# A change to a kernel

A Trainium2 kernel in Tile. Each change is traced through the code before it is run; then its result is given, and at the end why.

## The inputs

The reference program's inputs, by name, type and shape:

~~~text
L0_attn_hidden_states: float32 [4, 256, 256]
L0_attn_w_qkv: float32 [768, 256]
L0_attn_q_norm_w: float32 [256]
L0_attn_k_norm_w: float32 [256]
L0_attn_w_o: float32 [256, 256]
L0_ffn_w_up_q: int32 [1024, 256]
L0_ffn_w_up_scale: float32 [1024, 4]
L0_ffn_b_up: float32 [1024]
L0_ffn_w_up_lora_a: float32 [256, 16]
L0_ffn_w_up_lora_b: float32 [16, 1024]
L0_ffn_w_down_q: int32 [256, 1024]
L0_ffn_w_down_scale: float32 [256, 16]
L0_ffn_b_down: float32 [256]
L0_ffn_w_down_lora_a: float32 [1024, 16]
L0_ffn_w_down_lora_b: float32 [16, 256]
L1_attn_W_xproj: float32 [160, 256]
L1_attn_b_xproj: float32 [160]
L1_attn_W_dt: float32 [256, 128]
L1_attn_b_dt: float32 [256]
L1_attn_A_log: float32 [256, 16]
L1_ffn_ln1_w: float32 [256]
L1_ffn_ln2_w: float32 [256]
L1_ffn_Wq: float32 [256, 4096]
L1_ffn_Wk: float32 [256, 512]
L1_ffn_Wv: float32 [256, 512]
L1_ffn_Wo: float32 [4096, 256]
L1_ffn_Wr: float32 [256, 32]
L1_ffn_expert_bias: float32 [32]
L1_ffn_Wg: float32 [32, 256, 128]
L1_ffn_Wu: float32 [32, 256, 128]
L1_ffn_Wd: float32 [32, 128, 256]
L1_ffn_Wsg: float32 [256, 128]
L1_ffn_Wsu: float32 [256, 128]
L1_ffn_Wsd: float32 [128, 256]
~~~

## The kernel

This version passes the check below. Parts that the changes do not touch are left out, as marked.

~~~python
import math
from contextlib import ExitStack
import concourse.bass as bass
from concourse import mybir
from concourse.masks import make_identity
from concourse._compat import with_exitstack
F32 = mybir.dt.float32
I32 = mybir.dt.int32
BF16 = mybir.dt.bfloat16
AF = mybir.ActivationFunctionType
ALU = mybir.AluOpType
AX = mybir.AxisListType
SYNC = mybir.DependencyInfo(mybir.DependencyClass.Sync, mybir.DependencyReason.DATA)
P = 128
B = 4
S = 256
D = 256
ORDER = mybir.DependencyInfo(mybir.DependencyClass.NoSync, mybir.DependencyReason.SCHED_ONLY)
NT = B * S // P
BIG = 1e30
TINY = 2.0**-24
NH0 = 16
HD0 = 16
FF = 1024
DR = 128
NS = 16
NH = 32
KVH = 4
HD = 128
NE = 32
TOPK = 8
CAP = B * S
FEWEST = B * S * TOPK // P
TILES = FEWEST + NE - 1
STEP = 4
ROW = D + NE + 1
SUMS = 3
PAIRS = NH // 2
OPEN_AT = 22
@with_exitstack
def block_kernel(ctx: ExitStack, tc, out, a):
    nc = tc.nc
    V, A, G, T = nc.vector, nc.scalar, nc.gpsimd, nc.tensor
    const = ctx.enter_context(tc.tile_pool(name="const", bufs=1, side="left"))
    stat = ctx.enter_context(tc.tile_pool(name="stat", bufs=4, side="left"))
    l1w = ctx.enter_context(tc.tile_pool(name="l1w", bufs=1, side="left"))
    gen = ctx.enter_context(tc.tile_pool(name="gen", bufs=8, side="left"))
    dram = ctx.enter_context(tc.tile_pool(name="dram", bufs=1, space=bass.MemoryType.DRAM))
    psum = ctx.enter_context(tc.tile_pool(name="psum", bufs=2, space=bass.MemoryType.PSUM))
    def ps(name, tag="w"):
        return psum.tile([P, 512], F32, tag=tag, name=name, bufs=5 if tag == "w" else 3)
    def g2(name, dtype=F32):
        return gen.tile([P, 512], dtype, tag="g2", name=name)
    def halves(t):
        return t.rearrange("p (t d) -> p t d", t=2)
    def load(pool, src, shape, name, dtype=F32, bufs=None):
        t = pool.tile(shape, dtype, tag=name, name=name, bufs=bufs)
        nc.sync.dma_start(out=t, in_=src)
        return t
    A.preload_act_table_set("natural_log_exp_and_others")
    x = const.tile([P, NT, D], F32, tag="x", name="x")
    x_dram = a["x"].rearrange("(t p) d -> p t d", p=P)
    def load_x(b):
        nc.sync.dma_start(out=x[:, 2 * b : 2 * b + 2, :], in_=x_dram[:, 2 * b : 2 * b + 2, :])
    load_x(0)
    early = ExitStack()
    l0w = early.enter_context(tc.tile_pool(name="l0w", bufs=1, side="right"))
    wqkv = load(l0w, a["wqkvT"].rearrange("(c p) n -> p c n", p=P), [P, 2, 3 * D], "wqkv")
    rc0 = load(l0w, a["rope0c"].rearrange("p (t k d) -> p t k d", t=2, k=2), [P, 2, 2, HD0], "rc0")
    rs0 = load(l0w, a["rope0s"].rearrange("p (t k d) -> p t k d", t=2, k=2), [P, 2, 2, HD0], "rs0")
    qkw = load(l0w, a["qkw"].partition_broadcast(P), [P, 2 * D], "qkw")
    wo0 = load(l0w, a["woT"].rearrange("(c p) n -> p c n", p=P), [P, 2, D], "wo0")
    ident = const.tile([P, P], F32, tag="ident", name="ident")
    make_identity(nc, ident)
    masks = const.tile([P, 4 * P], F32, tag="masks", name="masks")
    G.memset(masks, 0.0)
    for c in (1, 3):
        G.affine_select(
            out=masks[:, c * P : (c + 1) * P], in_=masks[:, c * P : (c + 1) * P],
            pattern=[[-1, P]], compare_op=ALU.is_ge, fill=BIG, base=0, channel_multiplier=1,
        )
    G.affine_select(
        out=masks[:, 2 * P : 3 * P], in_=masks[:, 2 * P : 3 * P],
        pattern=[[1, P]], compare_op=ALU.is_gt, fill=BIG, base=0, channel_multiplier=-1,
    )
    mask_first = masks[:, P : 2 * P]
    mask_window = masks[:, 2 * P : 4 * P]
    mask_causal = masks[:, 0 : 2 * P]
    ones16 = const.tile([P, P], BF16, tag="ones16", name="ones16")
    before16 = const.tile([P, P], BF16, tag="before16", name="before16")
    G.memset(ones16, 1.0)
    G.memset(before16, 1.0)
    G.affine_select(
        out=before16, in_=before16, pattern=[[1, P]], compare_op=ALU.is_gt, fill=0.0,
        base=0, channel_multiplier=-1,
    )
    part = const.tile([P, 1], F32, tag="part", name="part")
    parti = const.tile([P, 1], I32, tag="parti", name="parti")
    G.iota(parti, pattern=[[0, 1]], base=0, channel_multiplier=1)
    G.tensor_copy(part, parti)
    enum = const.tile([P, NE], F32, tag="enum", name="enum")
    enumi = const.tile([P, NE], I32, tag="enumi", name="enumi")
    G.iota(enumi, pattern=[[1, NE]], base=0, channel_multiplier=0)
    G.tensor_copy(enum, enumi)
    base1 = const.tile([P, NE], F32, tag="base1", name="base1")
    V.tensor_scalar(base1, enum, float(CAP), 1.0, ALU.mult, ALU.add)
    ones_ne = const.tile([P, NE], F32, tag="ones_ne", name="ones_ne")
    V.memset(ones_ne, 1.0)
    chosen = const.tile([P, NE], F32, tag="chosen", name="chosen")
    V.memset(chosen, 0.0)
    slots = dram.tile([NE * CAP, ROW], F32, tag="slots", name="slots")
    sums = [dram.tile([CAP + P, D], F32, tag=f"sum{j}", name=f"sum{j}") for j in range(SUMS)]
    def rsqrt(ve, n, name):
        y = stat.tile([P, n], F32, tag=f"rsq_y{n}", name=f"{name}_y")
        t = stat.tile([P, n], F32, tag=f"rsq_t{n}", name=f"{name}_t")
        r = stat.tile([P, n], F32, tag=f"rsq_r{n}", name=f"{name}_r")
        A.activation(t, ve, AF.Ln)
        A.activation(y, t, AF.Exp, scale=-0.5)
        V.tensor_tensor(t, y, y, ALU.mult)
        V.tensor_tensor(t, t, ve, ALU.mult)
        V.tensor_scalar(t, t, -0.5, 1.5, ALU.mult, ALU.add)
        V.tensor_tensor(r, y, t, ALU.mult)
        return r
    def layer_norm(dst, src, name):
        st = stat.tile([P, 2, 6], F32, tag="ln_st", name=f"{name}_st")
        mv = stat.tile([P, 2, 2], F32, tag="ln_mv", name=f"{name}_mv")
        ve = stat.tile([P, 2], F32, tag="ln_ve", name=f"{name}_ve")
        for t in range(2):
            V.bn_stats(st[:, t, :], src[:, t, :])
            V.bn_aggr(mv[:, t, :], st[:, t, :])
        V.tensor_scalar(ve, mv[:, :, 1], 1e-5, None, ALU.add)
        r = rsqrt(ve, 2, name)
        for t in range(2):
            V.tensor_scalar(
                dst[:, t, :], src[:, t, :], mv[:, t, 0:1], r[:, t : t + 1], ALU.subtract, ALU.mult
            )
    def rms_scale(src, eps, name):
        ss = stat.tile([P, 2], F32, tag="rms_ss", name=f"{name}_ss")
        ve = stat.tile([P, 2], F32, tag="rms_ve", name=f"{name}_ve")
        junk = g2(f"{name}_junk")
        for t in range(2):
            A.activation(junk[:, 0:D], src[:, t, :], AF.Square, accum_out=ss[:, t : t + 1])
        V.tensor_scalar(ve, ss, 1.0 / D, eps, ALU.mult, ALU.add)
        return rsqrt(ve, 2, name)
    def transposed(src, name):
        pt = halves(ps(name))
        for t in range(2):
            for c in range(2):
                T.transpose(
                    pt[:, c, t * P : (t + 1) * P], src[:, t, c * P : (c + 1) * P], ident
                )
        return pt
    def rows(b):
        return x[:, 2 * b : 2 * b + 2, :]
    w_up = l0w.tile([P, 2, FF], F32, tag="w_up", name="w_up")
    w_dn = l0w.tile([P, FF // P, D], F32, tag="w_dn", name="w_dn")
    def dequantise(deq):
        up_a = load(deq, a["upaT"], [16, D], "up_a")
        up_b = load(deq, a["upb"], [16, FF], "up_b")
        dn_a = load(deq, a["dnaT"], [16, FF], "dn_a")
        dn_b = load(deq, a["dnb"], [16, D], "dn_b")
        dnq = a["dnq"].rearrange("(c p) d -> p c d", p=P)
        dns = a["dns"].rearrange("(c j) d -> j c d", j=2)
        for c in range(2):
            for h in range(2):
                cols = slice(h * 512, (h + 1) * 512)
                q, s = g2(f"upq{c}_{h}", I32), g2(f"ups{c}_{h}")
                nc.sync.dma_start(out=q, in_=a["upq"][c * P : (c + 1) * P, cols])
                for j in range(2):
                    nc.sync.dma_start(
                        out=s[j * 64 : (j + 1) * 64, :],
                        in_=a["ups"][2 * c + j, cols].partition_broadcast(64),
                    )
                V.scalar_tensor_tensor(s, q, -7.5, s, ALU.add, ALU.mult)
                pl = ps(f"lora_up{c}_{h}")
                T.matmul(pl, up_a[:, c * P : (c + 1) * P], up_b[:, cols], start=True, stop=True)
                V.tensor_tensor(w_up[:, c, cols], s, pl, ALU.add)
                yield
        for k in range(4):
            q, s = halves(g2(f"dnq{k}", I32)), halves(g2(f"dns{k}"))
            nc.sync.dma_start(out=q, in_=dnq[:, 2 * k : 2 * k + 2, :])
            for j in range(2):
                nc.sync.dma_start(
                    out=s[j * 64 : (j + 1) * 64, :, :],
                    in_=dns[j][2 * k : 2 * k + 2, :].partition_broadcast(64),
                )
            V.scalar_tensor_tensor(s, q, -7.5, s, ALU.add, ALU.mult)
            pl = halves(ps(f"lora_dn{k}"))
            for i in range(2):
                r = 2 * k + i
                T.matmul(pl[:, i, :], dn_a[:, r * P : (r + 1) * P], dn_b, start=True, stop=True)
            V.tensor_tensor(w_dn[:, 2 * k : 2 * k + 2, :], s, pl, ALU.add)
            yield
    l0 = early.enter_context(tc.tile_pool(name="l0", bufs=1, side="right"))
    def l0_project(b, seq):
        xn = halves(g2(f"l0_xn{b}"))
        layer_norm(xn, rows(b), f"l0_ln{b}")
        pT = transposed(xn, f"l0_pT{b}")
        xT = halves(g2(f"l0_xT{b}"))
        A.copy(xT, pT)
        v_sb = l0.tile([P, 2, D], F32, tag="v", name=f"l0_v{b}", bufs=2)
        qT = [l0.tile([P, S], F32, tag="qkT", name=f"l0_qT{b}_{j}", bufs=11) for j in range(4)]
        kT = [l0.tile([P, S], F32, tag="qkT", name=f"l0_kT{b}_{j}", bufs=11) for j in range(4)]
        for t in range(2):
            tok = slice(t * P, (t + 1) * P)
            pqk = ps(f"l0_pqk{b}_{t}")
            pv = ps(f"l0_pv{b}_{t}")[:, :D]
            for c in range(2):
                T.matmul(pqk, xT[:, c, tok], wqkv[:, c, 0 : 2 * D], start=c == 0, stop=c == 1)
            for c in range(2):
                T.matmul(pv, xT[:, c, tok], wqkv[:, c, 2 * D :], start=c == 0, stop=c == 1)
            A.copy(v_sb[:, t, :], pv)
            r = rms_scale(halves(pqk), 1e-6, f"l0_rms{b}_{t}")
            yield
            qn = g2(f"l0_qn{b}_{t}").rearrange("p (k h d) -> p k h d", k=2, h=NH0)
            qf = qn.rearrange("p k h d -> p k (h d)")
            for k in range(2):
                V.scalar_tensor_tensor(
                    qf[:, k, :], pqk[:, k * D : (k + 1) * D], r[:, k : k + 1],
                    qkw[:, k * D : (k + 1) * D], ALU.mult, ALU.mult,
                )
            t1 = g2(f"l0_t1{b}_{t}").rearrange("p (k h d) -> p k h d", k=2, h=NH0)
            t2 = g2(f"l0_t2{b}_{t}").rearrange("p (k h d) -> p k h d", k=2, h=NH0)
            half = HD0 // 2
            def table(tab, lo, n):
                return tab[:, t, :, lo : lo + n].unsqueeze(2).to_broadcast([P, 2, NH0, n])
            V.tensor_tensor(t1, qn, table(rc0, 0, HD0), ALU.mult)
            V.tensor_tensor(t2[:, :, :, 0:half], qn[:, :, :, half:], table(rs0, 0, half), ALU.mult)
            V.tensor_tensor(
                t2[:, :, :, half:], qn[:, :, :, 0:half], table(rs0, half, half), ALU.mult
            )
            for k, dst in ((0, qT), (1, kT)):
                pad = pads[k]
                G.tensor_tensor(pad[:, :, 0:HD0], t1[:, k], t2[:, k], ALU.add)
                ptr = ps(f"l0_ptr{b}_{t}_{k}").rearrange("p (j t) -> p j t", j=4)
                src = pad.rearrange("p (j h) d -> p j (h d)", j=4)
                for j in range(4):
                    T.transpose(ptr[:, j, :], src[:, j, :], ident)
                for j in range(4):
                    if k == 0:
                        V.tensor_copy(dst[j][:, tok], ptr[:, j, :])
                    else:
                        A.copy(dst[j][:, tok], ptr[:, j, :])
            yield
        low = l0.tile([P, NH0, 2], F32, tag="low", name=f"l0_low{b}", bufs=2)
        den = l0.tile([P, 2, NH0], F32, tag="den", name=f"l0_den{b}", bufs=2)
        av = ps(f"l0_av{b}", "acc").rearrange("p (t h d) -> p t h d", t=2, h=NH0)
        seq.update(qT=qT, kT=kT, v=v_sb, low=low, den=den, av=av)
    def l0_softmax(b, h, seq):
        low, den = seq["low"], seq["den"]
        j, r0 = h // 4, 32 * (h % 4)
        part = slice(r0, r0 + HD0)
        qT, kT = seq["qT"][j], seq["kT"][j]
        sc = ps(f"l0_sc{b}_{h}")
        T.matmul(sc[:, 0:P], qT[part, 0:P], kT[part, 0:P], start=True, stop=True)
        T.matmul(sc[:, P : 3 * P], qT[part, P:S], kT[part, :], start=True, stop=True)
        pr = l0.tile([P, 3 * P], F32, tag="pr", name=f"l0_pr{b}_{h}", bufs=3)
        for t, cols, mask in ((0, slice(0, P), mask_first), (1, slice(P, 3 * P), mask_window)):
            V.tensor_tensor_reduce(
                pr[:, cols], sc[:, cols], mask, 1.0, 3.0e38,
                ALU.add, ALU.min, low[:, h, t : t + 1],
            )
            A.activation(
                pr[:, cols], pr[:, cols], AF.Exp, scale=-1.0,
                bias=low[:, h, t : t + 1], accum_out=den[:, t, h : h + 1],
            )
        return pr
    def l0_flip(b, h, pr):
        ptr = ps(f"l0_ppt{b}_{h}")
        for i in range(3):
            T.transpose(ptr[:, i * P : (i + 1) * P], pr[:, i * P : (i + 1) * P], ident)
        prT = l0.tile([P, 3 * P], F32, tag="prT", name=f"l0_prT{b}_{h}", bufs=2)
        if h % 2 == 0:
            V.tensor_copy(prT, ptr[:, : 3 * P])
        else:
            A.copy(prT, ptr[:, : 3 * P])
        return prT
    def l0_values(b, h, seq, prT):
        v_sb, av = seq["v"], seq["av"]
        hc = slice(h * HD0, (h + 1) * HD0)
        T.matmul(av[:, 0, h, :], prT[:, 0:P], v_sb[:, 0, hc], start=True, stop=True)
        T.matmul(av[:, 1, h, :], prT[:, P : 2 * P], v_sb[:, 0, hc], start=True, stop=False)
        T.matmul(av[:, 1, h, :], prT[:, 2 * P :], v_sb[:, 1, hc], start=False, stop=True)
    def l0_close(b, seq):
        rden = stat.tile([P, 2, NH0], F32, tag="rden", name=f"l0_rden{b}")
        V.reciprocal(rden, seq["den"])
        o = halves(g2(f"l0_o{b}"))
        V.tensor_tensor(
            o.rearrange("p t (h d) -> p t h d", h=NH0), seq["av"],
            rden.unsqueeze(3).to_broadcast([P, 2, NH0, HD0]), ALU.mult,
        )
        pT = transposed(o, f"l0_poT{b}")
        oT = halves(g2(f"l0_oT{b}"))
        A.copy(oT, pT)
        po = halves(ps(f"l0_po{b}"))
        for t in range(2):
            for c in range(2):
                T.matmul(
                    po[:, t, :], oT[:, c, t * P : (t + 1) * P], wo0[:, c, :],
                    start=c == 0, stop=c == 1,
                )
        V.tensor_tensor(rows(b), rows(b), po, ALU.add)
    def l0_attention(b):
        seq = {}
        yield from l0_project(b, seq)
        prs, prTs = {}, {}
        for h in range(NH0 + 3):
            if h < NH0:
                prs[h] = l0_softmax(b, h, seq)
            if 0 <= h - 2 < NH0:
                prTs[h - 2] = l0_flip(b, h - 2, prs.pop(h - 2))
            if h >= 3:
                l0_values(b, h - 3, seq, prTs.pop(h - 3))
            yield
        l0_close(b, seq)
    def feed_forward(b):
        xn = halves(g2(f"ff_xn{b}"))
        layer_norm(xn, rows(b), f"ff_ln{b}")
        pT = transposed(xn, f"ff_pT{b}")
        xT = halves(g2(f"ff_xT{b}"))
        A.copy(xT, pT)
        G.tensor_tensor(rows(b), rows(b), b_dn.unsqueeze(1).to_broadcast([P, 2, D]), ALU.add)
        yield
        pd = halves(ps(f"ff_pd{b}", "acc"))
        NF = FF // P
        for f2 in range(NF // 2):
            pu = halves(ps(f"ff_pu{b}_{f2}"))
            hT = halves(l0.tile([P, 2 * S], F32, tag="hT", name=f"ff_hT{b}_{f2}", bufs=2))
            for i in range(2):
                f = 2 * f2 + i
                for c in range(2):
                    T.matmul(
                        pu[:, i, :], w_up[:, c, f * P : (f + 1) * P], xT[:, c, :],
                        start=c == 0, stop=c == 1,
                    )
            for i in range(2):
                f = 2 * f2 + i
                A.activation(hT[:, i, :], pu[:, i, :], AF.Relu, bias=b_up[:, f : f + 1])
            for i in range(2):
                f = 2 * f2 + i
                for t in range(2):
                    T.matmul(
                        pd[:, t, :], hT[:, i, t * P : (t + 1) * P], w_dn[:, f, :],
                        start=f == 0 and t == 0, stop=f == NF - 1 and t == 1,
                        skip_group_check=True,
                    )
            yield
        V.tensor_tensor(rows(b), rows(b), pd, ALU.add)
    def scan(b):
        xn = halves(g2(f"sm_xn{b}"))
        layer_norm(xn, rows(b), f"sm_ln{b}")
        pT = transposed(xn, f"sm_pT{b}")
        xT = halves(g2(f"sm_xT{b}"))
        A.copy(xT, pT)
        pr = ps(f"sm_pr{b}")
        for c in range(2):
            T.matmul(pr[:, 0:S], wx[:, c, 0:DR], xT[:, c, :], start=c == 0, stop=c == 1)
        for c in range(2):
            T.matmul(pr[:96, S:], wx[:, c, DR:], xT[:, c, :], start=c == 0, stop=c == 1)
        dr = g2(f"sm_dr{b}")[:, 0:S]
        A.activation(dr, pr[:, 0:S], AF.Identity, bias=bx1)
        bcf = g2(f"sm_bcf{b}")
        A.activation(bcf[:96, 0:S], pr[:96, S:], AF.Identity, bias=bx2)
        bc = sw.tile([96, S], BF16, tag="bc", name=f"sm_bc{b}", bufs=2)
        V.tensor_copy(bc, bcf[:96, 0:S])
# ... lines 366 to 371 left out
        dt = halves(sw.tile([P, 2 * S], F32, tag="dt", name=f"sm_dt{b}"))
        u = halves(sw.tile([P, 2 * S], F32, tag="u", name=f"sm_u{b}"))
# ... lines 374 to 381 left out
        A.activation(e, e, AF.Exp, scale=-1.0)
# ... lines 383 to 391 left out
        y = ps(f"sm_y{b}", "acc")
        for n in range(NS):
# ... lines 394 to 405 left out
            w = sw.tile([P, 2, S], F32, tag="w", name=f"sm_w{b}_{n}", bufs=2)
            V.tensor_tensor(w, u, pbc[:, 0:1, :].to_broadcast([P, 2, S]), ALU.mult)
            hs = sw.tile([P, 2, S], F32, tag="hs", name=f"sm_h{b}_{n}", bufs=2)
# ... lines 409 to 412 left out
            hc = sw.tile([P, 2, S], F32, tag="hc", name=f"sm_hc{b}_{n}", bufs=2)
# ... lines 414 to 418 left out
        py = halves(ps(f"sm_py{b}"))
# ... lines 420 to 425 left out
    def rope(src, which, name):
# ... lines 427 to 429 left out
        t1 = halves(l1.tile([P, 2 * S], F32, tag="t", name=f"{name}_t1", bufs=3))[:, :n, :]
        t2 = halves(l1.tile([P, 2 * S], F32, tag="t", name=f"{name}_t2", bufs=3))[:, :n, :]
        dst = l1.tile([P, n, S], F32, tag=f"rot{n}", name=f"{name}_rot", bufs=2)
# ... lines 433 to 440 left out
    def open1(b):
        xn = l1.tile([P, 2, D], F32, tag="xn", name=f"at_xn{b}", bufs=2)
# ... lines 443 to 447 left out
        pT = transposed(hn, f"at_pT{b}")
        hT = l1.tile([P, 2, S], F32, tag="hT", name=f"at_hT{b}", bufs=2)
        for c in range(2):
            A.activation(hT[:, c, :], pT[:, c, :], AF.Copy, scale=ln1[:, c : c + 1])
        v_sb = l1.tile([P, 2, KVH * HD], F32, tag="v", name=f"at_v{b}", bufs=2)
# ... lines 453 to 460 left out
    def keys(b, g, hT):
        pk = ps(f"at_pk{b}_{g}")[:, :S].unsqueeze(1)
        for c in range(2):
            T.matmul(
                pk[:, 0, :], wk[:, c, g * HD : (g + 1) * HD], hT[:, c, :],
                start=c == 0, stop=c == 1,
            )
        return rope(pk, 1, f"at_k{b}_{g}")
    wq_dram = a["Wq"].rearrange("(c p) n -> p c n", p=P)
    wo_dram = a["Wo"].rearrange("(h p) n -> p h n", p=P)
    def queries(b, h0, hT):
        wq = l1.tile([P, 2, 2 * HD], F32, tag="wq", name=f"at_wq{b}_{h0}", bufs=3)
        nc.sync.dma_start(out=wq, in_=wq_dram[:, :, h0 * HD : (h0 + 2) * HD])
        pq = halves(ps(f"at_pq{b}_{h0}"))
        for i in range(2):
            for c in range(2):
                T.matmul(
                    pq[:, i, :], wq[:, c, i * HD : (i + 1) * HD], hT[:, c, :],
                    start=c == 0, stop=c == 1,
                )
        return rope(pq, 0, f"at_q{b}_{h0}")
    def outputs(b, h0):
        wo = l1.tile([P, 2, D], F32, tag="wo", name=f"at_wo{b}_{h0}", bufs=4)
        nc.sync.dma_start(out=wo, in_=wo_dram[:, h0 : h0 + 2, :])
        return wo
    scaled = []
    def softmax1(b, h0, qT, kT):
        nm = f"{b}_{h0}"
        low = stat.tile([P, 4], F32, tag="at_low", name=f"at_low{nm}")
        den = stat.tile([P, 4], F32, tag="at_den", name=f"at_den{nm}")
        rden = stat.tile([P, 4], F32, tag="at_rden", name=f"at_rden{nm}")
        prs = []
        spans = ((0, slice(0, P), mask_first), (1, slice(P, 3 * P), mask_causal))
        for i in range(2):
# ... lines 495 to 497 left out
            pr = l1.tile([P, 3 * P], F32, tag="pr", name=f"at_pr{nm}_{i}", bufs=5)
# ... lines 499 to 522 left out
    def flip1(b, h0, prs):
# ... lines 524 to 533 left out
        pT0 = l1.tile([P, 2, S], F32, tag="pT0", name=f"at_pT0{nm}", bufs=2)
        pT1 = l1.tile([P, 2, P], F32, tag="pT1", name=f"at_pT1{nm}", bufs=2)
# ... lines 536 to 538 left out
    def values1(b, h0, v_sb, pT):
        nm, g = f"{b}_{h0}", h0 // (NH // KVH)
        cols = slice(g * HD, (g + 1) * HD)
        pav = halves(ps(f"at_pav{nm}"))
        T.matmul(pav, v_sb[:, 0, cols], pT[0], start=True, stop=False)
        T.matmul(pav[:, :, P:], v_sb[:, 1, cols], pT[1], start=False, stop=True)
        oT = l1.tile([P, 2, S], F32, tag="oT", name=f"at_oT{nm}", bufs=2)
        A.copy(oT, pav)
        return oT
    def project1(h0, po, oT, wo):
        for i in range(2):
            for t in range(2):
                T.matmul(
                    po[:, t, :], oT[:, i, t * P : (t + 1) * P], wo[:, i, :],
                    start=h0 + i == 0 and t == 0, stop=h0 + i == NH - 1 and t == 1,
                    skip_group_check=True,
                )
    def zeros():
        fills = [slots[e * CAP : (e + 1) * CAP, :] for e in range(NE)]
        fills += [t[:, :] for t in sums]
        for i, dst in enumerate(fills):
            n = dst.shape[0] // P
            z = l1w.tile([P, ROW], F32, tag="zero", name=f"zero{i}")
            G.memset(z, 0.0)
            nc.sync.dma_start(
                out=dst.rearrange("(p k) d -> p k d", k=n),
                in_=z[:, 0 : dst.shape[1]].unsqueeze(1).to_broadcast([P, n, dst.shape[1]]),
            )
            yield
    def close1(b, xn, po):
# ... lines 569 to 571 left out
        row = l1w.tile([P, 2, ROW], F32, tag="row", name=f"mo_row{b}", bufs=2)
# ... lines 573 to 577 left out
        pT = transposed(row, f"mo_pT{b}")
# ... lines 579 to 581 left out
    NTL = TILES + 1
    def plan():
        c16 = stat.tile([P, NE], BF16, tag="mo_chosen16", name="plan_c16", bufs=1)
        V.tensor_copy(c16, chosen)
        pc = ps("plan_pc")[:, 0:NE]
        T.matmul(pc, ones16, c16, start=True, stop=True)
        def small(name, n=NE, dtype=F32):
            return end[0].tile([P, n], dtype, tag=f"plan_{name}", name=f"plan_{name}", bufs=1)
        count, tiles, cum, junk = small("count"), small("tiles"), small("cum"), small("junk")
        ti = small("ti", dtype=I32)
        ex, one, live = small("ex", 1), small("one"), small("live", 1)
# ... lines 593 to 615 left out
        pv = ps("plan_pv")[:, 0 : 3 * NTL].rearrange("p (q i) -> p q i", q=3)
# ... lines 617 to 621 left out
        which = end[0].tile([P, NTL], F32, tag="which", name="which", bufs=1)
        V.tensor_copy(which, pv[:, 1, :])
        arm = end[0].tile([1, 1], I32, tag="arm", name="arm", bufs=1)
        V.tensor_scalar(arm, total[0:1], float(STEP - 1 - FEWEST), None, ALU.add)
        V.tensor_scalar(arm, arm, STEP.bit_length() - 1, None, ALU.arith_shift_right)
        regs = end[0].tile([1, 2, NTL], I32, tag="regs", name="regs", bufs=1)
        V.tensor_copy(regs[:, 0, :], pv[0:1, 0, :])
        V.tensor_scalar(regs[:, 1, :], pv[0:1, 1, :], 2.0 * P, None, ALU.mult)
        lo = end[0].tile([P, NTL], F32, tag="lo", name="lo", bufs=1)
        hi = end[0].tile([P, NTL], F32, tag="hi", name="hi", bufs=1)
# ... lines 632 to 638 left out
    def route(b, row):
        nm = f"mo{b}"
        def small(name, shape=(P, 2, NE), dtype=F32):
            return stat.tile(list(shape), dtype, tag=f"mo_{name}", name=f"{nm}_{name}", bufs=1)
# ... lines 643 to 648 left out
        mask, mask16 = small("mask"), small("mask16", dtype=BF16)
        chosen16 = small("chosen16", (P, NE), BF16)
        wt, slot = row[:, :, D : D + NE], small("slot")
        top, tops = small("top", (P, 2, TOPK)), small("tops", (P, 2, TOPK))
        tot, rtot = small("tot", (P, 2)), small("rtot", (P, 2))
        A.activation(score, pl, AF.Exp, scale=-1.0)
# ... lines 655 to 678 left out
        at = small("at", (P, 2, TOPK), I32)
# ... lines 680 to 687 left out
        for t in range(2):
            for k in range(TOPK):
# ... lines 690 to 695 left out
                tc.add_manual_dep(inst, scaled[-1].name, ORDER, reason="spreads the transfers")
                scatters.append(inst)
                if k % 2:
                    yield
    def attention():
        work = [(b, h0) for b in range(B) for h0 in range(0, NH, 2)]
        seqs, kTs, pos = {0: open1(0)}, {}, {}
        qTs, prs, pTs, oTs, wos = {}, {}, {}, {}, {}
        routing = iter(())
        for i in range(len(work) + 4):
            if i < len(work):
                b, h0 = work[i]
                if h0 % (NH // KVH) == 0:
                    kTs[b, h0 // (NH // KVH)] = keys(b, h0 // (NH // KVH), seqs[b][1])
                qTs[i] = queries(b, h0, seqs[b][1])
                if h0 == OPEN_AT and b + 1 < B:
                    seqs[b + 1] = open1(b + 1)
            if 0 <= i - 1 < len(work):
                b, h0 = work[i - 1]
                prs[i - 1] = softmax1(b, h0, qTs.pop(i - 1), kTs[b, h0 // (NH // KVH)])
            if 0 <= i - 2 < len(work):
                wos[i - 2] = outputs(*work[i - 2])
                pTs[i - 2] = flip1(*work[i - 2], prs.pop(i - 2))
            if 0 <= i - 3 < len(work):
                b, h0 = work[i - 3]
                oTs[i - 3] = values1(b, h0, seqs[b][2], pTs.pop(i - 3))
            if i >= 4:
                b, h0 = work[i - 4]
                if h0 == 0:
                    pos[b] = halves(ps(f"at_po{b}", "acc"))
                project1(h0, pos[b], oTs.pop(i - 4), wos.pop(i - 4))
                if h0 == NH - 2:
                    routing = close1(b, seqs.pop(b)[0], pos.pop(b))
            next(routing, None)
            yield
        yield from routing
    def chain(*streams):
        for s in streams:
            yield from s
    def timed(stream, start, span, steps):
        return [stream, start, span / steps]
    def play(must, may=()):
        live = [*must, *may]
        while any(e in live for e in must):
            one = min(live, key=lambda e: e[1])
            one[1] += one[2]
            if next(one[0], live) is live:
                live.remove(one)
    b_up = load(l0w, a["bup"], [P, FF // P], "b_up")
    b_dn = load(l0w, a["bdn"].partition_broadcast(P), [P, D], "b_dn")
    pads = []
    for i in range(2):
        pad = l0.tile([P, NH0, 32], F32, tag=f"pad{i}", name=f"pad{i}")
        G.memset(pad, 0.0)
        pads.append(pad)
    tT = const.tile([P, 2, B * S], F32, tag="tT", name="tT")
    for b in range(1, B):
        load_x(b)
    wx = l1w.tile([P, 2, DR + 96], F32, tag="wx", name="wx")
    bx2 = l1w.tile([96, 1], F32, tag="bx2", name="bx2")
    sel = l1w.tile([96, 2 * NS], BF16, tag="sel", name="sel")
    na = l1w.tile([P, 2, NS], F32, tag="na", name="na")
    decays = [
        l1w.tile([P, 2, S], F32, tag=f"decay{i}", name=f"decay{i}") for i in range(3)
    ]
    with tc.tile_pool(name="deq", bufs=1, side="left") as deq:
        first = l0_attention(0)
        ready = dequantise(deq)
        second = l0_attention(1)
        play(
            [timed(first, 0, 24, 24), timed(ready, 1, 24, 9)],
            [timed(second, 14, 24, 24)],
        )
    wx_dram = a["wxT"].rearrange("(c p) n -> p c n", p=P)
    nc.sync.dma_start(out=wx[:, :, : DR + 32], in_=wx_dram)
    for q in (1, 2):
        nc.sync.dma_start(
            out=wx[:, :, DR + 32 * q : DR + 32 * (q + 1)], in_=wx_dram[:, :, DR:]
        )
    bx1 = load(l1w, a["bx1"], [P, 1], "bx1")
    for q in range(3):
        nc.sync.dma_start(out=bx2[32 * q : 32 * (q + 1), :], in_=a["bx2"])
    wdt = load(l1w, a["wdtT"], [P, D], "wdt")
    bdt = load(l1w, a["bdt"], [P, 2], "bdt")
    alog = load(l1w, a["alog"].rearrange("(c p) n -> p c n", p=P), [P, 2, NS], "alog")
    ln1 = load(l1w, a["ln1"], [P, 2], "ln1")
    ln2c = load(l1w, a["ln2"], [P, 2], "ln2c")
    wk = load(l1w, a["Wk"].rearrange("(c p) n -> p c n", p=P), [P, 2, KVH * HD], "wk")
    wv = load(l1w, a["Wv"].rearrange("(c p) n -> p c n", p=P), [P, 2, KVH * HD], "wv")
    rope1 = load(l1w, a["rope1"].rearrange("p (k t) -> p k t", k=4), [P, 4, S], "rope1")
    wr = load(l1w, a["Wr"].rearrange("(c p) n -> p c n", p=P), [P, 2, NE], "wr")
    eb = load(l1w, a["eb"].partition_broadcast(P), [P, NE], "eb")
    for q in range(0, 96, 32):
        G.tensor_copy(sel[q : q + 32], ident[q : q + 32, q : q + 32])
    A.activation(na, alog, AF.Exp)
    V.tensor_scalar(na, na, -1.0, None, ALU.mult)
    for d in decays:
        G.memset(d, 0.0)
    pln2 = ps("pln2")[:, 0:D]
    for c in range(2):
        T.matmul(
            pln2[:, c * P : (c + 1) * P], ln2c[:, c : c + 1].to_broadcast([P, P]), ident,
            start=True, stop=True,
        )
    ln2 = l1w.tile([P, D], F32, tag="ln2", name="ln2")
    A.copy(ln2, pln2)
    late = ExitStack()
    l1 = late.enter_context(tc.tile_pool(name="l1", bufs=2, side="left"))
    scans = ExitStack()
    sw = scans.enter_context(tc.tile_pool(name="ssm", bufs=1, side="left"))
    upper = {b: chain(feed_forward(b), scan(b)) for b in range(B)}
    heads = {1: second, 2: l0_attention(2), 3: l0_attention(3)}
    def drained(stream):
        for _ in stream:
            pass
    def sequence(b):
        if b in heads:
            drained(heads[b])
        yield from upper[b]
    def lower():
        pairs = attention()
        drained(after[0])
        for b in range(B):
            for i in range(PAIRS):
                if i == OPEN_AT // 2 and b + 1 < B:
                    drained(after[b + 1])
                if b == B - 1 and i == 0:
                    early.close()
                    scans.close()
                    wres = ctx.enter_context(tc.tile_pool(name="wres", bufs=1, side="right"))
                    end.append(ctx.enter_context(tc.tile_pool(name="end", bufs=1, side="right")))
                    wgu.append(wres.tile([P, 2, NE, 2 * P], F32, tag="wgu", name="wgu"))
                if b == B - 1:
                    for c in range(2):
                        for k, w in ((0, "Wg"), (1, "Wu")):
                            nc.sync.dma_start(
                                out=wgu[0][:, c, 2 * i : 2 * i + 2, k * P : (k + 1) * P],
                                in_=a[w][i][:, :, c, :],
                            )
                    if i == PAIRS // 2:
                        sw2 = g2("shared_gu").rearrange("p (k c n) -> p k c n", k=2, c=2)
                        for k, w in ((0, "Wsg"), (1, "Wsu")):
                            nc.sync.dma_start(
                                out=sw2[:, k], in_=a[w].rearrange("(c p) i -> p c i", p=P)
                            )
                        sdw = g2("shared_d")[:, 0:D]
                        nc.sync.dma_start(out=sdw, in_=a["Wsd"])
                        shared_w.extend((sw2[:, 0], sw2[:, 1], sdw))
                next(pairs)
                yield
        drained(pairs)
    shared_w = []
    wgu = []
    after = {b: sequence(b) for b in range(B)}
    play(
        [
            timed(after[0], 24, 52, 25),
            timed(heads[1], 24, 30, 14),
            timed(after[1], 76, 60, 25),
            timed(heads[2], 40, 80, 24),
            timed(after[2], 150, 110, 25),
            timed(heads[3], 120, 110, 24),
            timed(after[3], 270, 140, 25),
            timed(lower(), 76, 4 * 130, 4 * PAIRS),
            timed(zeros(), 26, 120, NE + SUMS),
        ]
    )
    def shared():
        sgw, suw, sdw = shared_w
        acts = []
        for h in range(2):
            cols = slice(h * 512, (h + 1) * 512)
            pg, pu = ps(f"pg{h}"), ps(f"pu{h}")
            for c in range(2):
                T.matmul(pg, sgw[:, c, :], tT[:, c, cols], start=c == 0, stop=c == 1)
            for c in range(2):
                T.matmul(pu, suw[:, c, :], tT[:, c, cols], start=c == 0, stop=c == 1)
            act = g2(f"act_s{h}")
            A.activation(act, pg, AF.Silu)
            V.tensor_tensor(act, act, pu, ALU.mult)
            acts.append(act)
        for t in range(NT):
            pd = ps(f"pd{t}", "acc")[:, :D]
            T.matmul(
                pd, acts[t // 4][:, (t % 4) * P : (t % 4 + 1) * P], sdw, start=True, stop=True
            )
            V.tensor_tensor(x[:, t, :], x[:, t, :], pd, ALU.add)
    shared()
    late.close()
    moe = ctx.enter_context(tc.tile_pool(name="moe", bufs=2, side="left", reuse_waits="tile"))
    regs, which, lo, hi, arm = tables
    wd = moe.tile([P, NE, D], F32, tag="wd", name="wd", bufs=1)
    for i in range(NE // 4):
        nc.sync.dma_start(
            out=wd[:, 4 * i : 4 * i + 4, :].rearrange("p (j k) d -> p j k d", k=2),
            in_=a["Wd"][2 * i : 2 * i + 2].rearrange("j p k d -> p j k d"),
        )
    first_row, weights = {}, {}
    def slots_in(i):
# ... lines 895 to 907 left out
        g = moe.tile([P, ROW], F32, tag="xg", name=f"xg{i}", bufs=9)
        inst = nc.sync.dma_start(out=g, in_=slots[bass.ds(first_row.pop(i), P), :]).ins
        for s in scatters:
            tc.add_manual_dep(inst, s.name, SYNC, reason="reads rows that were scattered")
        return g
    def flip(i, g):
        pT = halves(ps(f"mx_pT{i}")[:, 0 : 2 * P])
        for c in range(2):
            T.transpose(pT[:, c, :], g[:, c * P : (c + 1) * P], ident)
        xT = moe.tile([P, 2, P], F32, tag="xT", name=f"mx_xT{i}", bufs=3)
        A.copy(xT, pT)
        return xT
    def gate(i, xT):
        pgu = ps(f"mx_pgu{i}")[:, 0 : 2 * P]
        for c in range(2):
            T.matmul(
                pgu, xT[:, c, :],
                wgu[0][:, c, :, :].rearrange("p e n -> p (e n)")[:, bass.ds(weights[i], 2 * P)],
                start=c == 0, stop=c == 1,
            )
        sg = moe.tile([P, P], F32, tag="sg", name=f"mx_sg{i}", bufs=3)
        A.activation(sg, pgu[:, 0:P], AF.Silu)
        return sg, pgu
    def weigh(i, g):
        junk = moe.tile([P, NE], F32, tag="wj", name=f"mx_wj{i}")
        w = moe.tile([P, 1], F32, tag="w", name=f"mx_w{i}", bufs=3)
        V.scalar_tensor_tensor(
            junk, enum, which[:, i : i + 1], g[:, D : D + NE], ALU.is_equal, ALU.mult, accum_out=w
        )
        at = moe.tile([P, 1], I32, tag="at", name=f"at{i}", bufs=16)
        V.tensor_scalar(
            at, g.bitcast(I32)[:, D + NE :], lo[:, i : i + 1], hi[:, i : i + 1], ALU.max, ALU.min
        )
        return w, at
    def activate(i, sg, pgu, w):
        act = moe.tile([P, P], F32, tag="ac", name=f"mx_act{i}", bufs=3)
        V.scalar_tensor_tensor(act, sg, w, pgu[:, P:], ALU.mult, ALU.mult)
        return act
    def turn(i, act):
        pa = ps(f"mx_pa{i}")[:, 0:P]
        T.transpose(pa, act, ident)
        return pa
    def turned(i, pa):
        aT = moe.tile([P, P], F32, tag="aT", name=f"mx_aT{i}", bufs=3)
        V.tensor_copy(aT, pa)
        return aT
    def down(i, aT):
        po = ps(f"mx_po{i}", "acc")[:, 0:D]
        T.matmul(
            po, aT, wd.rearrange("p e n -> p (e n)")[:, bass.ds(weights.pop(i), D)],
            start=True, stop=True,
        )
        return po
    def slots_out(i, po, at):
        o = moe.tile([P, D], F32, tag="o", name=f"mx_o{i}", bufs=5)
        V.tensor_copy(o, po)
        G.indirect_dma_start(
            out=sums[i % SUMS], out_offset=bass.IndirectOffsetOnAxis(ap=at, axis=0),
            in_=o, in_offset=None, compute_op=ALU.add,
        )
    def experts(n):
        g, xT, gu, wa, act, pa, aT, po = {}, {}, {}, {}, {}, {}, {}, {}
# ... lines 970 to 995 left out
    for t in range(0, NT, 2):
        two = slice(t, t + 2)
        parts = moe.tile([P, SUMS, 2, D], F32, tag="parts", name=f"parts{t}", bufs=2)
# ... lines 999 to 1006 left out
_OUTS = [((B, S, D), "float32")]
# ... lines 1008 to 1010 left out
    def angles(d, n):
        inv = f32(1.0) / f32(10000.0) ** (np.arange(0, d, 2, dtype=f32) / f32(d))
        return np.arange(n, dtype=f32)[:, None] * inv[None, :]
# ... lines 1014 to 1017 left out
    def by_token(t):
        t = np.stack([t * k0, t], 1).astype(f32)
        return np.ascontiguousarray(t.reshape(2, P, 2, HD0).transpose(1, 0, 2, 3)).reshape(P, -1)
# ... lines 1021 to 1026 left out
def kernel(**inputs):
# ... lines 1028 to 1033 left out
    def by_part(v):
        return v.reshape(-1, P).T
    def pairs(w):
        return w.reshape(NE // 2, 2, 2, P, P).transpose(0, 3, 1, 2, 4)
# ... lines 1038 to 1080 left out
    for name, v in host.items():
        v = _np.ascontiguousarray(v)
        arrays[f"in_{name}_dram"] = v
        args[name] = nc.dram_tensor(
# ... lines 1085 to 1087 left out
    out = nc.dram_tensor(
# ... lines 1089 to 1095 left out
~~~

## The check

Each version is built for the chip and then run in the instruction-level simulator with its race detector on. The run must end, and the outputs must be finite and agree with the reference within bounds. A version can fail by a data race, a semaphore race, a deadlock, NaN or inf, wrong values, a read of memory that it has not written, or a refusal by the build. The simulator fills memory that was never written with NaN and refuses most reads of bytes that still belong to an earlier tile. Tile gives a tile its slot at its first write; tiles of one tag take their slots in the order in which the code first writes them, while other ready work may be reordered; a deadlock over slots is found when the kernel is built. The race detector takes semaphore waits and drains, with what follows from them, as order. Queue order serves between TensorE's matmuls and transposes, except in the row-tile case below; on another engine it does not order a compute instruction's write after an earlier compute instruction's read, whatever the distance. It also counts as data races, when nothing orders them, two engines on one PSUM bank and 32-partition quadrant, reads included; two matmuls from different row tiles of one tiling mode into one bank and quadrant; and two Pool instructions in which different Q7 cores both read or both write the same 16 partitions, the cores being counted from each operand's start partition. A wait on an engine's compute instruction covers its earlier compute instructions. Most reads of SBUF or PSUM bytes last written under another tensor's name are refused, padding included.

## Change 1, to the kernel above

~~~diff
--- before.py
+++ after.py
@@ -69,7 +69,7 @@
     rc0 = load(l0w, a["rope0c"].rearrange("p (t k d) -> p t k d", t=2, k=2), [P, 2, 2, HD0], "rc0")
     rs0 = load(l0w, a["rope0s"].rearrange("p (t k d) -> p t k d", t=2, k=2), [P, 2, 2, HD0], "rs0")
     qkw = load(l0w, a["qkw"].partition_broadcast(P), [P, 2 * D], "qkw")
-    wo0 = load(l0w, a["woT"].rearrange("(c p) n -> p c n", p=P), [P, 2, D], "wo0")
+    wo0 = l0w.tile([P, NH0 // 4, D], F32, tag="wo0", name="wo0")
     ident = const.tile([P, P], F32, tag="ident", name="ident")
     make_identity(nc, ident)
     masks = const.tile([P, 4 * P], F32, tag="masks", name="masks")
@@ -192,15 +192,28 @@
             V.tensor_tensor(w_dn[:, 2 * k : 2 * k + 2, :], s, pl, ALU.add)
             yield
     l0 = early.enter_context(tc.tile_pool(name="l0", bufs=1, side="right"))
+    sets = []
+    def l0_set(pool):
+        i = len(sets)
+        qpads = [pool.tile([P, NH0, 32], F32, tag=f"qpad{t}", name=f"qpad{i}_{t}") for t in range(2)]
+        kpad = pool.tile([P, NH0, 32], F32, tag="kpad", name=f"kpad{i}")
+        v = pool.tile([P, 2, NH0, 32], F32, tag="v", name=f"l0_v{i}")
+        G.memset(kpad, -1.0)
+        for pad in qpads:
+            G.memset(pad, 0.0)
+        G.memset(v, 0.0)
+        G.memset(v[:, :, :, HD0 : HD0 + 1], 1.0)
+        sets.append({"pool": pool, "qpads": qpads, "kpad": kpad, "v": v})
     def l0_project(b, seq):
         xn = halves(g2(f"l0_xn{b}"))
         layer_norm(xn, rows(b), f"l0_ln{b}")
         pT = transposed(xn, f"l0_pT{b}")
         xT = halves(g2(f"l0_xT{b}"))
         A.copy(xT, pT)
-        v_sb = l0.tile([P, 2, D], F32, tag="v", name=f"l0_v{b}", bufs=2)
-        qT = [l0.tile([P, S], F32, tag="qkT", name=f"l0_qT{b}_{j}", bufs=11) for j in range(4)]
-        kT = [l0.tile([P, S], F32, tag="qkT", name=f"l0_kT{b}_{j}", bufs=11) for j in range(4)]
+        kept = sets[1]
+        pool, qpads, kpad, v_sb = kept["pool"], kept["qpads"], kept["kpad"], kept["v"]
+        qT = pool.tile([P, NH0 // 4, S], F32, tag="qkT", name=f"l0_qT{b}", bufs=2)
+        kT = pool.tile([P, NH0 // 4, S], F32, tag="qkT", name=f"l0_kT{b}", bufs=2)
         for t in range(2):
             tok = slice(t * P, (t + 1) * P)
             pqk = ps(f"l0_pqk{b}_{t}")
@@ -209,7 +222,7 @@
                 T.matmul(pqk, xT[:, c, tok], wqkv[:, c, 0 : 2 * D], start=c == 0, stop=c == 1)
             for c in range(2):
                 T.matmul(pv, xT[:, c, tok], wqkv[:, c, 2 * D :], start=c == 0, stop=c == 1)
-            A.copy(v_sb[:, t, :], pv)
+            A.copy(v_sb[:, t, :, 0:HD0], pv.rearrange("p (h d) -> p h d", h=NH0))
             r = rms_scale(halves(pqk), 1e-6, f"l0_rms{b}_{t}")
             yield
             qn = g2(f"l0_qn{b}_{t}").rearrange("p (k h d) -> p k h d", k=2, h=NH0)
@@ -229,88 +242,115 @@
             V.tensor_tensor(
                 t2[:, :, :, half:], qn[:, :, :, 0:half], table(rs0, half, half), ALU.mult
             )
-            for k, dst in ((0, qT), (1, kT)):
-                pad = pads[k]
+            for k, dst, pad in ((0, qT, qpads[t]), (1, kT, kpad)):
                 G.tensor_tensor(pad[:, :, 0:HD0], t1[:, k], t2[:, k], ALU.add)
-                ptr = ps(f"l0_ptr{b}_{t}_{k}").rearrange("p (j t) -> p j t", j=4)
-                src = pad.rearrange("p (j h) d -> p j (h d)", j=4)
-                for j in range(4):
-                    T.transpose(ptr[:, j, :], src[:, j, :], ident)
-                for j in range(4):
-                    if k == 0:
-                        V.tensor_copy(dst[j][:, tok], ptr[:, j, :])
-                    else:
-                        A.copy(dst[j][:, tok], ptr[:, j, :])
+                turn_heads(
+                    dst[:, :, tok], pad, f"l0_ptr{b}_{t}_{k}", V.tensor_copy if k == 0 else A.copy
+                )
             yield
-        low = l0.tile([P, NH0, 2], F32, tag="low", name=f"l0_low{b}", bufs=2)
-        den = l0.tile([P, 2, NH0], F32, tag="den", name=f"l0_den{b}", bufs=2)
-        av = ps(f"l0_av{b}", "acc").rearrange("p (t h d) -> p t h d", t=2, h=NH0)
-        seq.update(qT=qT, kT=kT, v=v_sb, low=low, den=den, av=av)
-    def l0_softmax(b, h, seq):
-        low, den = seq["low"], seq["den"]
-        j, r0 = h // 4, 32 * (h % 4)
-        part = slice(r0, r0 + HD0)
-        qT, kT = seq["qT"][j], seq["kT"][j]
-        sc = ps(f"l0_sc{b}_{h}")
-        T.matmul(sc[:, 0:P], qT[part, 0:P], kT[part, 0:P], start=True, stop=True)
-        T.matmul(sc[:, P : 3 * P], qT[part, P:S], kT[part, :], start=True, stop=True)
-        pr = l0.tile([P, 3 * P], F32, tag="pr", name=f"l0_pr{b}_{h}", bufs=3)
-        for t, cols, mask in ((0, slice(0, P), mask_first), (1, slice(P, 3 * P), mask_window)):
-            V.tensor_tensor_reduce(
-                pr[:, cols], sc[:, cols], mask, 1.0, 3.0e38,
-                ALU.add, ALU.min, low[:, h, t : t + 1],
-            )
+        seq.update(qT=qT, kT=kT, v=v_sb, pads=qpads)
+    def turn_heads(dst, pad, name, copy):
+        ptr = ps(name).rearrange("p (j t) -> p j t", j=4)
+        src = pad.rearrange("p (j h) d -> p j (h d)", j=4)
+        for j in range(4):
+            T.transpose(ptr[:, j, :], src[:, j, :], ident)
+        copy(dst, ptr)
+    def l0_pair(u):
+        return [(2 * u + i, 32 * ((2 * u + i) % 4)) for i in range(2)], u // 2
+    def l0_lowest(b, u, seq):
+        pair, j = l0_pair(u)
+        qT, kT = seq["qT"], seq["kT"]
+        scs = [ps(f"l0_sc{b}_{h}") for h, _ in pair]
+        for q, cols in ((0, slice(0, P)), (1, slice(P, 3 * P))):
+            for (h, r0), sc in zip(pair, scs):
+                rows_ = slice(r0, r0 + HD0)
+                T.matmul(
+                    sc[:, cols], qT[rows_, j, q * P : (q + 1) * P],
+                    kT[rows_, j, 0 : cols.stop - cols.start], start=True, stop=True,
+                )
+        for (h, _), sc in zip(pair, scs):
+            junk = l0.tile([P, 3 * P], F32, tag="junk", name=f"l0_junk{b}_{h}", bufs=1)
+            for t, cols, mask in ((0, slice(0, P), mask_first), (1, slice(P, 3 * P), mask_window)):
+                V.tensor_tensor_reduce(
+                    junk[:, cols], sc[:, cols], mask, 1.0, 3.0e38,
+                    ALU.add, ALU.min, seq["pads"][t][:, h, HD0 : HD0 + 1],
+                )
+    def l0_softmax(b, u, seq):
+        pair, j = l0_pair(u)
+        qT, kT = seq["qT"], seq["kT"]
+        scs = [ps(f"l0_sT{b}_{h}") for h, _ in pair]
+        for k, cols in ((0, slice(0, 3, 2)), (1, slice(1, 2))):
+            for (h, r0), sc in zip(pair, scs):
+                rows_ = slice(r0, r0 + HD0 + 1)
+                T.matmul(
+                    sc.rearrange("p (c q) -> p c q", c=4)[:, cols, :],
+                    kT[rows_, j, k * P : (k + 1) * P], qT[rows_, j, k * P :],
+                    start=True, stop=True,
+                )
+        pr = l0.tile([P, 6, P], F32, tag="pr", name=f"l0_pr{b}_{u}", bufs=3)
+        for i, sc in enumerate(scs):
             A.activation(
-                pr[:, cols], pr[:, cols], AF.Exp, scale=-1.0,
-                bias=low[:, h, t : t + 1], accum_out=den[:, t, h : h + 1],
-            )
+                pr[:, i::2, :], sc[:, 0 : 3 * P].rearrange("p (c q) -> p c q", c=3),
+                AF.Exp, scale=-1.0,
+            )
+        G.affine_select(
+            out=pr[:, 0:4, :], in_=pr[:, 0:4, :], pattern=[[0, 4], [1, P]],
+            compare_op=ALU.is_ge, fill=0.0, base=0, channel_multiplier=-1,
+        )
+        G.affine_select(
+            out=pr[:, 4:6, :], in_=pr[:, 4:6, :], pattern=[[0, 2], [-1, P]],
+            compare_op=ALU.is_gt, fill=0.0, base=0, channel_multiplier=1,
+        )
         return pr
-    def l0_flip(b, h, pr):
-        ptr = ps(f"l0_ppt{b}_{h}")
-        for i in range(3):
-            T.transpose(ptr[:, i * P : (i + 1) * P], pr[:, i * P : (i + 1) * P], ident)
-        prT = l0.tile([P, 3 * P], F32, tag="prT", name=f"l0_prT{b}_{h}", bufs=2)
-        if h % 2 == 0:
-            V.tensor_copy(prT, ptr[:, : 3 * P])
-        else:
-            A.copy(prT, ptr[:, : 3 * P])
-        return prT
-    def l0_values(b, h, seq, prT):
-        v_sb, av = seq["v"], seq["av"]
-        hc = slice(h * HD0, (h + 1) * HD0)
-        T.matmul(av[:, 0, h, :], prT[:, 0:P], v_sb[:, 0, hc], start=True, stop=True)
-        T.matmul(av[:, 1, h, :], prT[:, P : 2 * P], v_sb[:, 0, hc], start=True, stop=False)
-        T.matmul(av[:, 1, h, :], prT[:, 2 * P :], v_sb[:, 1, hc], start=False, stop=True)
+    def l0_values(b, u, seq, pr):
+        pair, j = l0_pair(u)
+        av, v_sb = seq["av"], seq["v"]
+        for k in range(2):
+            for i, (h, r0) in enumerate(pair):
+                T.matmul(
+                    av[r0 : r0 + 32, j % 2, k * P :], v_sb[:, k, h, :],
+                    pr[:, i::4, :] if k == 0 else pr[:, 2 + i, :],
+                    start=k == 0, stop=k == 1, skip_group_check=True,
+                )
+    def l0_divide(b, j2, seq):
+        o, oT = g2(f"l0_o{b}_{j2}"), g2(f"l0_oT{b}_{j2}")
+        A.copy(o, seq["av"].rearrange("p j q -> p (j q)"))
+        den = ps(f"l0_den{b}_{j2}")
+        T.matmul(den, spread, o, start=True, stop=True)
+        V.reciprocal(oT, den)
+        V.tensor_tensor(oT, oT, o, ALU.mult)
+        seq[j2] = halves(oT)
     def l0_close(b, seq):
-        rden = stat.tile([P, 2, NH0], F32, tag="rden", name=f"l0_rden{b}")
-        V.reciprocal(rden, seq["den"])
-        o = halves(g2(f"l0_o{b}"))
-        V.tensor_tensor(
-            o.rearrange("p t (h d) -> p t h d", h=NH0), seq["av"],
-            rden.unsqueeze(3).to_broadcast([P, 2, NH0, HD0]), ALU.mult,
-        )
-        pT = transposed(o, f"l0_poT{b}")
-        oT = halves(g2(f"l0_oT{b}"))
-        A.copy(oT, pT)
         po = halves(ps(f"l0_po{b}"))
         for t in range(2):
-            for c in range(2):
+            for j in range(4):
                 T.matmul(
-                    po[:, t, :], oT[:, c, t * P : (t + 1) * P], wo0[:, c, :],
-                    start=c == 0, stop=c == 1,
+                    po[:, t, :], seq[j // 2][:, j % 2, t * P : (t + 1) * P], wo0[:, j, :],
+                    start=j == 0, stop=j == 3,
                 )
         V.tensor_tensor(rows(b), rows(b), po, ALU.add)
     def l0_attention(b):
         seq = {}
         yield from l0_project(b, seq)
-        prs, prTs = {}, {}
-        for h in range(NH0 + 3):
-            if h < NH0:
-                prs[h] = l0_softmax(b, h, seq)
-            if 0 <= h - 2 < NH0:
-                prTs[h - 2] = l0_flip(b, h - 2, prs.pop(h - 2))
-            if h >= 3:
-                l0_values(b, h - 3, seq, prTs.pop(h - 3))
+        for u in range(NH0 // 2):
+            l0_lowest(b, u, seq)
+            yield
+        for t in range(2):
+            turn_heads(
+                seq["qT"][:, :, t * P : (t + 1) * P], seq["pads"][t], f"l0_ptr{b}_{t}_2",
+                V.tensor_copy if t == 0 else A.copy,
+            )
+        prs = {}
+        for u in range(NH0 // 2 + 2):
+            if u < NH0 // 2:
+                prs[u] = l0_softmax(b, u, seq)
+            if u >= 2:
+                i = u - 2
+                if i % 4 == 0:
+                    seq["av"] = halves(ps(f"l0_av{b}_{i // 4}", "acc"))
+                l0_values(b, i, seq, prs.pop(i))
+                if i % 4 == 3:
+                    l0_divide(b, i // 4, seq)
             yield
         l0_close(b, seq)
     def feed_forward(b):
@@ -743,11 +783,17 @@
                 live.remove(one)
     b_up = load(l0w, a["bup"], [P, FF // P], "b_up")
     b_dn = load(l0w, a["bdn"].partition_broadcast(P), [P, D], "b_dn")
-    pads = []
-    for i in range(2):
-        pad = l0.tile([P, NH0, 32], F32, tag=f"pad{i}", name=f"pad{i}")
-        G.memset(pad, 0.0)
-        pads.append(pad)
+    spread = l0.tile([P, 4, 32], F32, tag="spread", name="spread")
+    for r in range(4):
+        G.tensor_copy(
+            spread[:, r, :], ident[:, 32 * r + HD0 : 32 * r + HD0 + 1].to_broadcast([P, 32])
+        )
+    spread = spread.rearrange("p r c -> p (r c)")
+    G.memset(wo0, 0.0)
+    for r in range(4):
+        nc.sync.dma_start(
+            out=wo0[32 * r : 32 * r + HD0], in_=a["woT"].rearrange("(j r d) n -> r d j n", r=4, d=HD0)[r]
+        )
     tT = const.tile([P, 2, B * S], F32, tag="tT", name="tT")
     for b in range(1, B):
         load_x(b)
@@ -759,6 +805,8 @@
         l1w.tile([P, 2, S], F32, tag=f"decay{i}", name=f"decay{i}") for i in range(3)
     ]
     with tc.tile_pool(name="deq", bufs=1, side="left") as deq:
+        l0_set(deq)
+        l0_set(l0)
         first = l0_attention(0)
         ready = dequantise(deq)
         second = l0_attention(1)
~~~

### Trace

1. The diff, hunk by hunk.
   - `wo0` becomes a tile [P, 4, D] in `l0w`, filled later.
   - `l0_set(pool)` makes two `qpads`, a `kpad` and a padded `v`, and appends them to `sets`.
   - `l0_project` takes `kept = sets[1]`. `qT` and `kT` become single tiles of tag `qkT`, bufs=2, in that set's pool. `v` is written strided.
   - Pads now go through `turn_heads`, with one copy per transpose group.
   - `l0_lowest`, `l0_softmax`, `l0_values` and `l0_divide` replace softmax, flip and values. They use PSUM tags `w` (5 banks) and `acc` (3 banks).
   - `l0_close` contracts over four padded blocks, and `l0_attention` gets a new schedule.
   - `pads` are replaced by `spread` and the loads of `wo0`.
   - `l0_set(deq)` and `l0_set(l0)` run before the streams.

2. Operands of the score path. Query channel 16 holds the minimum and `kpad` channel 16 holds -1, so the 17-row contraction gives s - low, and Exp with scale -1 gives exp(low - s). `rows_` starts at 0/32/64/96, which are legal row tiles. The two heads of a pair run in different row tiles but have separate `ps` tiles, hence separate banks. The Trainium skill, in its page on PSUM, says different row tiles may not share a bank and quadrant at once. Here they do not.

3. Layout of `pr`. For k=0, `slice(0, 3, 2)` fills chunks 0 and 2 with (k0,q0) and (k0,q1). k=1 fills chunk 1 with (k1,q1). Activation puts chunk c of head i at index 2c+i. Indices 0..3 keep q - k >= 0 and indices 4..5 keep k - q > 0, which is causal plus window. `pr[:, i::4, :]` gives i and 4+i, 256 query columns, and `pr[:, 2 + i, :]` adds to columns P onwards. The shapes agree.

4. `av` accumulation. Head h writes 32 partitions at r0, and j % 2 picks a 256-column half. Does the later `start` in a quadrant destroy an earlier head? Each head finishes k=0 and k=1 before the next j enters its quadrant, and `start` clears bits, not data. The sums stand.

5. Division. `spread` copies identity column 32r+16 across 32 columns, so `den` at every row of block r is row 32r+16 of `o`, where `v` channel 16 is 1.0. Padding rows of `o` are zero, and `wo0` is memset to 0 before its four DMAs into rows 32r..32r+15. Row 16 gives 1 times a zero weight. Nothing unwritten is read, as `l0_set` zeroes all pads, and GpSimd touches only SBUF here.

6. Space: `qkT` goes from 11 KiB to 8, `pr` and `prT` from 7.5 to 9, plus 1.5 of `junk`, three pads of 2 KiB against two, and 2 KiB more of `wo0`. Set 0 adds 10 KiB in `deq`. Growth is small and the full total cannot be formed from the printed lines.

7. Which set does each sequence use? `kept = sets[1]` has no dependence on b. Set 0, in `deq`, is written by memsets and never read. So `first` and `second` share `qpads`, `kpad`, `v` and the two `qkT` slots. Do they overlap in code order? `timed(first, 0, 24, 24)` advances at times 0, 1, 2..., and `timed(second, 14, 24, 24)` at 14, 15, ....
   - `first` calls 1-4 (times 0-3): project.
   - Calls 5-12 (times 4-11): lowest, u=0..7.
   - Call 13 (time 12): turns the pads again, softmax u=0.
   - Call 15 (time 14): softmax u=2, values 0.
   - Call 20 (time 19): softmax u=7, values 5.
   - Call 22 (time 21): values 7.
   - Call 23 (time 22): close.

   They overlap from time 14 on.

8. Values under the overlap. At time 14 `first` comes earlier in `live`, so its values 0 is recorded. Then `second` records `A.copy(v_sb[:, t, :, 0:HD0], ...)` for t=0 into the same tile `v`. At time 15 `first` records values 1, reading `v_sb[:, 0, h, :]`. Dependencies follow the recorded order, so heads 2 and 3 of sequence 0 multiply sequence 1's values. `v` t=1 is overwritten at time 16. That is finite and wrong, provided the kernel builds. The `qpads` were already turned at time 12, so they escape.

9. Slots of `qkT`. The tiles are qT0, kT0 (both slots), then qT1, kT1. At time 15 `second` call 2 records the first write of qT1, `copy(dst, ptr)` for t=0. It needs a slot from qT0 or kT0, and both are read until `first` call 20 (softmax u=7, j=3), recorded at time 19. A late reader alone is no cycle, as ready work may overtake the blocked copy. Does that reader depend on the blocked copy?

10. The `w` banks. `second` call 2 writes `l0_ptr1_0_0` and `l0_ptr1_0_1`, whose banks stay held until their copies get `qkT` slots. Call 3 (time 16) takes and frees pqk and pv. Call 4 (time 17) adds `l0_ptr1_1_0` and `l0_ptr1_1_1`, also held by copies into qT1 and kT1. Four of five banks are held. `first` call 19 (time 18), with u=6, can still squeeze its two score tiles one after another through the fifth bank.

11. Next, at time 18, `second` call 5 records `l0_lowest` u=0: the first writes of `l0_sc1_0` and `l0_sc1_1` are matmuls reading qT1 and kT1. After that, at time 19, `first` call 20 records `l0_sT0_14` and `l0_sT0_15`, same tag `w`. Tiles of a tag are first written in code order, so `l0_sT0_14` must wait behind `l0_sc1_0`. The chain: `l0_sc1_0` needs qT1 filled; qT1 needs a `qkT` slot; that needs the last reads of qT0/kT0; those are the matmuls into `l0_sT0_14` and `l0_sT0_15`; these stand behind `l0_sc1_0` in `w`. The cycle closes whichever of the two slots is offered and does not rest on engine timing.

12. Could a later pair break it? `first` ends at call 23 only after u=7, and `second` must be reached at time 18 before time 19 by `min(live, ...)`. `ready` acts at 1 + 2.67k and reorders neither of them. Streams 2 and 3 follow `second` through `drained`, beyond this point.

13. Weighing: sharing `sets[1]` gives two faults. The slot cycle across `qkT` and `w` is found when the kernel is built, ahead of any execution. The overwritten `v` would give wrong values if the scheduler let the score tiles pass. The former is met first, so a deadlock is the forecast, with wrong values as the runner-up.

Verdict before the run: it deadlocks (chance of passing: 2 in 100).

### Result

The version deadlocked.

~~~text
DeadlockException: Deadlock detected!
Tile l0_qT1_521 (needed by I-584, InstTensorCopy from kernel.py::257) is waiting for a slot of tag 'qkT' of pool 'l0' (bufs=2); all of that tag's slots are held by l0_kT0_205, l0_qT0_204.
If the tiles on a line above must be live at the same time, raise bufs= for their tag or give some of them another tag.
  line 1139, in kernel: with _tile.TileContext(nc) as tc:
~~~

## Trying a fix

Steps 7 to 11 found it: `l0_qT1_521`, copied at I-584, waits for slots held by `l0_qT0_204` and `l0_kT0_205`. Sequence 0 needs set 0. The closing of `deq` confines 1 to 3 to set 1, so `heads[2]` must start after `heads[1]` ends, near time 52, not at 40.

~~~diff
--- before.py
+++ after.py
@@ -211,5 +211,5 @@
         xT = halves(g2(f"l0_xT{b}"))
         A.copy(xT, pT)
-        kept = sets[1]
+        kept = sets[min(b, 1)]
         pool, qpads, kpad, v_sb = kept["pool"], kept["qpads"], kept["kpad"], kept["v"]
         qT = pool.tile([P, NH0 // 4, S], F32, tag="qkT", name=f"l0_qT{b}", bufs=2)
@@ -901,5 +901,5 @@
             timed(heads[1], 24, 30, 14),
             timed(after[1], 76, 60, 25),
-            timed(heads[2], 40, 80, 24),
+            timed(heads[2], 56, 64, 24),
             timed(after[2], 150, 110, 25),
             timed(heads[3], 120, 110, 24),
~~~

Sequences 0 and 1 no longer share `qkT` slots, pads or `v`. Set 1 passes to sequence 2 at 56 and, after its last call near 114.7, to sequence 3 at 120. `deq` gains 8 KiB for two `qkT` tiles, probably below the later peak of `l1` and `ssm`. The main remaining risks are slots of `g2`, `w` and `acc` under the new order, and a race in the new attention. Chance of passing: 82 in 100.

The patched version passed the check.

The run confirms that the two edits together pass; the patched version was not run on a chip. The patch cures the fault: sequences 0 and 1 hold separate sets. No run tested the start at 56 alone. It gives up the overlap of `heads[1]` and `heads[2]` from 40 to about 52. "must start after `heads[1]` ends" is too strong: its last read of set 1 comes in call 22, near 49.7.

## Why change 1 failed

The deciding rule, that tiles of one tag are first written in code order, comes from the check's description; the link through tag `w` is likely, as the message does not print it. Before the change eleven one-block slots protected these lines. By time 15 heads 0 to 11 were recorded, so six of eight tiles could be released; with three spare that makes nine for the eight wanted.

On a chip. The build stops while the instructions are being ordered, so no program exists and nothing reaches a chip.

The trace in hindsight. The forecast was right. Steps 7 and 9 to 11 decided it. The result settles the held `qkT` slots of step 9; the `w` chain of steps 10 and 11 agrees with the code but is not named.

Step 12 is false: "Streams 2 and 3 follow `second` through `drained`". `timed(heads[2], 40, 80, 24)` runs by itself, and `second` has 14 of 23 calls left at 24, the last at about 51.9.

Step 5 is false: "`l0_set` zeroes all pads". `kpad` is filled with -1.0.

Step 10 is wrong in one detail: call 3 takes `pqk` but does not free it. Its last reads are the `V.scalar_tensor_tensor` instructions of call 4, recorded before that call's transposes, so the count of four held banks stands.

The overwritten `v` of step 8 follows from the code but was not run. The patched version lacks it, through separate sets and the later start of `heads[2]`. The space total in step 6 was left unformed.

To carry over. When per-sequence tiles become shared sets, tabulate which interleaved streams use the same set, and compare the recorded time of the new stream's first write with the old stream's last read. Then look for any path by which that last reader waits for the blocked write, such as a second tag in which its tile stands, in code order, behind a tile whose first write needs the blocked data.
